# A change to a kernel

A Trainium2 kernel in raw Bass. Each change is traced through the code before it is run; then its result is given, and at the end why.

## The inputs

From the reference program:

~~~python
kernel_name = 'mk_seq_preln_d2_jaxref_r8_71c4a5'
~~~

The reference program's inputs, by name, type and shape:

~~~text
L0_attn_hidden_states: float32 [4, 512, 256]
L0_attn_W_in: float32 [4384, 256]
L0_attn_conv_w: float32 [2304, 4]
L0_attn_conv_b: float32 [2304]
L0_attn_dt_bias: float32 [32]
L0_attn_A_log: float32 [32]
L0_attn_D_param: float32 [32]
L0_attn_norm_w: float32 [2048]
L0_attn_W_out: float32 [256, 2048]
L0_ffn_w1: float32 [704, 256]
L0_ffn_w2: float32 [704, 256]
L0_ffn_w3: float32 [256, 704]
L1_attn_W_qkv: float32 [256, 768]
L1_attn_W_o: float32 [256, 256]
L1_ffn_gate_w: float32 [64, 256]
L1_ffn_e_bias: float32 [64]
L1_ffn_w1: float32 [64, 128, 256]
L1_ffn_w2: float32 [64, 256, 128]
L1_ffn_shared_up_w: float32 [512, 256]
L1_ffn_shared_down_w: float32 [256, 512]
~~~

## The kernel

This version passes the check below. Parts that the changes do not touch are left out, as marked.

~~~python
from contextlib import ExitStack
import numpy as np
import concourse.bass as bass
from concourse import mybir
ALU = mybir.AluOpType
ACT = mybir.ActivationFunctionType
AX = mybir.AxisListType
F32 = mybir.dt.float32
F16 = mybir.dt.float16
BF16 = mybir.dt.bfloat16
U32 = mybir.dt.uint32
P = 128
B, L, D = 4, 512, 256
T = L // P
KD = D // P
NTOK = B * L
H, HP, N = 32, 64, 128
INTER = H * HP
TAPS = 4
XS, BC, CC, DTC = INTER, 2 * INTER, 2 * INTER + N, 2 * INTER + 2 * N
PROJ = DTC + H
CT = (INTER + 2 * N) // P
G = 4
GH = H // G
GF = INTER // G
GK = GF // P
UNITS = T * G
# ... lines 28 to 34 left out
AQ = 4
AGROUPS = [(t, q) for half in range(2) for t in range(T) for q in range(half * 2, half * 2 + 2)]
AUNITS = [(g, t, q * AQ + h, T // (t + 1) or 1) for g, (t, q) in enumerate(AGROUPS)
# ... lines 38 to 41 left out
SH = 512
ST = SH // P
# ... lines 44 to 56 left out
        self.sem, self.step, self.per_row, self.start = sem, step, per_row, start
        self.total = 0
    def inc(self, instruction):
        self.total += 1
        instruction.then_inc(self.sem, self.step)
# ... lines 62 to 64 left out
    def upto(self, k, b=0):
        value = (self.start + k + b * self.per_row) * self.step
        assert value > 0
        return value
# ... lines 69 to 86 left out
def build(nc, a, per_row):
    with ExitStack() as ctx:
        signals = {}
        def sb(name, shape, dt=F32):
            return ctx.enter_context(nc.sbuf_tensor(name, shape, dt))
        def signal(name, step=1, start=0):
            s = Signal(ctx.enter_context(nc.semaphore(name)), step, per_row.get(name, 0), start)
            signals[name] = s
            return s
# ... lines 96 to 101 stand in the diff
        small = {}
        for group, fields in (("consts", CONSTS), ("params", PARAMS)):
            whole = small[group] = sb(group, [P, sum(fields.values())])
            first = 0
            for name, width in fields.items():
                small[name] = whole[:, first:first + width]
                first += width
        convw = small["convw"].rearrange("p (c t) -> p c t", c=CT)
        convb, dtb, expA, dpar, normw = (small[n] for n in ("convb", "dtb", "alog", "dpar", "normw"))
        gw = small["gw"].rearrange("p (k e) -> p k e", k=KD)
        ebias, ident, ones, iota8, iota64 = (small[n] for n in ("ebias", "ident", "ones", "iota8", "iota64"))
        upto_ = small["upto"]
        before = small["before"]
        slot0 = small["slot0"]
        noslot = small["noslot"]
        sum0 = small["sum0"]
        tokid, eps = small["tokid"], small["eps"]
# ... lines 119 to 121 left out
        identb = sb("identb", [P, P], BF16)
# ... lines 123 to 126 left out
        xb = sb("xb", [P, T, D])
# ... lines 128 to 137 left out
        pool_a = joint[:, KD * PROJ:KD * PROJ + T * INTER]
        pool_b = sb("pool_b", [P, T * INTER])
        pool_c = sb("pool_c", [P, 8192])
        def carve(buf, at, n, dt=F32):
            ap = buf[:, at:at + n]
            return ap if dt == F32 else ap.bitcast(dt)
        xdt = [carve(pool_a, i * 2048, 2048).rearrange("p (t f) -> p t f", t=T) for i in range(2)]
        Lx = carve(pool_a, 4096, 1024).rearrange("p (h i) -> p h i", h=GH)
# ... lines 146 to 153 stand in the diff
        sx = carve(pool_b, 6656, GF)
        dbuf = [carve(pool_b, 7168 + i * 512, 512) for i in range(2)]
        szT = [carve(pool_c, i * 2048, 2048).rearrange("p (c n) -> p c n", c=T) for i in range(2)]
        conv = [carve(pool_c, 4096 + i * 512, 512) for i in range(2)]
        xsf = [carve(pool_c, 5120 + i * 512, 512) for i in range(2)]
        gs = [carve(pool_c, 6144 + i * 512, 512) for i in range(2)]
        g2 = carve(pool_c, 7168, 512)
        ssqT = carve(pool_c, 7680, 512)
# ... lines 162 to 164 left out
        v_dt = sb("v_dt", [P, T, H])
        u_dt = sb("u_dt", [P, T, H])
        l_dt = sb("l_dt", [P, T, H])
# ... lines 168 to 176 stand in the diff
        ys_, yo = xn[:, 0:2, :].rearrange("p t n -> p (t n)"), xn[:, 2:4, :].rearrange("p t n -> p (t n)")
        pob = sb("pob", [P, T, D])
        h_hi = carve(pool_c, 0, 512, F16).rearrange("p (k n) -> p k n", k=KD)
        h_lo = carve(pool_c, 512, 512, F16).rearrange("p (k n) -> p k n", k=KD)
        sg = [carve(pool_c, 1024 + i * 512, 512) for i in range(2)]
        hid = [carve(pool_c, 2048 + i * 512, 512) for i in range(2)]
        hh = carve(pool_c, 3072, FT * 256, F16).rearrange("p (f n) -> p f n", f=FT)
        hl = carve(pool_c, 3072 + FT * 256, FT * 256, F16).rearrange("p (f n) -> p f n", f=FT)
        qks = carve(pool_a, 0, AH * L, BF16).rearrange("p (h s n) -> p h s n", s=2, h=AH)
        qs, ks = qks[:, :, 0], qks[:, :, 1]
        parts = [carve(pool_b, i * 1536, 1536, BF16).rearrange("p (s n) -> p s n", s=6) for i in range(2)]
        rest = [carve(pool_b, 3072 + i * L, L) for i in range(2)]
        vt = carve(pool_b, 4096, T * AH * AV).rearrange("p (t h n) -> p t h n", t=T, h=AH)
        pT = [carve(pool_c, at, 512) for at in (0, 512, 1024, 3840, 4352, 4864, 5376, 6144)]
        oT = [carve(pool_c, 3584 + i * P, P) for i in range(2)]
        yat = carve(pool_c, 1536, T * D).rearrange("p (t n) -> p t n", t=T)
        yT = carve(pool_c, 2560, KD * L).rearrange("p (k n) -> p k n", k=KD)
        wq = carve(pool_c, 6144, KD * D).rearrange("p (k n) -> p k n", k=KD)
        wk = carve(pool_c, 6656, KD * D).rearrange("p (k n) -> p k n", k=KD)
        wv = carve(pool_c, 7168, KD * D).rearrange("p (k n) -> p k n", k=KD)
        wo = carve(pool_c, 7680, KD * D).rearrange("p (k n) -> p k n", k=KD)
# ... lines 198 to 232 left out
        in_pool_c = pool_c.shape[1] // (BLOCK_T * D)
        part_sum = [[carve(pool_c, n * BLOCK_T * D, BLOCK_T * D) if n < in_pool_c
# ... lines 235 to 241 left out
        pro_act = signal("pro_act")
# ... lines 243 to 245 left out
        x_loaded = signal("x_loaded", 16)
        late_loaded = signal("late_loaded", 16)
        xnext_loaded = signal("xnext_loaded", 16)
        stored = signal("stored", 16, start=1)
        dstep = signal("dstep")
        settled = signal("settled")
        pstep = signal("pstep")
        ln_stats, ln_rstd, ln_xn, ln_T, ln_done = (signal(n) for n in ("ln_stats", "ln_rstd", "ln_xn", "ln_T", "ln_done"))
        h_lo_done = signal("h_lo_done")
# ... lines 255 to 262 stand in the diff
        g_ready, g_sq, ssq_mm, ssq_read, out_mm, po_read = (signal(n) for n in ("g_ready", "g_sq", "ssq_mm", "ssq_read", "out_mm", "po_read"))
        ms_mm, ms_ready, rms_rstd = signal("ms_mm"), signal("ms_ready"), signal("rms_rstd")
# ... lines 265 to 268 left out
        s_mm, max_done, mp_done, mT_mm, mrow_done, sT_mm, exp_done, pv_mm, oT_done, o_mm, o_done = (
            signal(n) for n in ("s_mm", "max_done", "mp_done", "mT_mm", "mrow_done", "sT_mm", "exp_done", "pv_mm", "oT_done", "o_mm", "o_done"))
        yT_mm, yT_done, wo_mm = (signal(n) for n in ("yT_mm", "yT_done", "wo_mm"))
        lg_mm, sc_ready, su_mm, sr_ready, hs_ready, sd_mm = (signal(n) for n in ("lg_mm", "sc_ready", "su_mm", "sr_ready", "hs_ready", "sd_mm"))
# ... lines 273 to 280 left out
        sums_loaded = [signal(f"sums_loaded{i}", 16) for i in range(BLOCKS)]
        pair_sum, final_sum = signal("pair_sum"), signal("final_sum")
# ... lines 283 to 289 stand in the diff
        VALUES_BEHIND = 2
        of_group = [[n for n, u in enumerate(AUNITS) if u[0] == g] for g in range(len(AGROUPS))]
        for g in range(len(AGROUPS) + 2):
            ahead = of_group[g] if g < len(AGROUPS) else []
            behind = of_group[g - 2] if g >= 2 else []
            turns = max(len(ahead), len(behind))
            for i in range(turns):
                if i < len(ahead):
                    attention_steps.append(("max", ahead[i]))
# ... lines 299 to 302 left out
        for g in range(len(AGROUPS)):
            last = of_group[g][-1] + VALUES_BEHIND
            i = attention_steps.index(("exp", last)) + 1 if last < len(AUNITS) else len(attention_steps)
# ... lines 306 to 321 left out
        def ahead_of(s):
# ... lines 323 to 325 left out
            x, z, turn = ([(kind, g, j) for j in range(GK)] for kind in "xzT")
# ... lines 327 to 330 left out
        for s in range(FIRST, LAST):
            if s == FIRST + 1:
                ring.append(tile_tb)
            for part in ahead_of(s):
                ring += part
# ... lines 336 to 340 left out
        def nth(kind, g, j):
            if kind == "x":
                return 2 + GK * g + j if g >= 0 else j
            return GK * g + j if kind == "z" else GK * g + j
        def decayed(u):
            return u - (u + T - 1) // T
        def grown(u):
# ... lines 348 to 355 stand in the diff
        def tile_count(b, n, t):
            return T * place(b, n) + t + 1
        def pair_count(b, n, p):
            return 2 * place(b, n) + p + 1
        def turned_bank(b, n, p_):
            return pb[3] if (b, n, p_) == (B - 1, 3, 1) else pb[p_]
        def logit_bank(b, p_):
            return pb[2 if p_ is None else 1 + p_]
        def position_bank(b, p_):
            return pb[5 if p_ is None else 1 + p_]
        def up_bank(b, f):
            return pb[f % 2 + (4 if b == B - 1 else 0)]
        def sum_bank(b, p_):
            return pb[p_ + (6 if b == B - 1 else 0)]
        def tiles_of(p_):
            return (0, T) if p_ is None else (2 * p_, 2 * p_ + 2)
        def nth_half(p_):
            return 1 if p_ is None else p_ + 1
        def norm_out(n):
            return {1: pob, 3: xrow}.get(n, xn)
        def norm_in(n):
            return pob if n == 0 else xb
# ... lines 378 to 392 left out
        def _(sp):
            def rows_of(x, b):
                return x.rearrange("b (t p) d -> b p t d", p=P)[b]
            xnext_loaded.inc(sp.dma_start(pob[:, :, :], rows_of(a["x"], 0)))
            for name in ("consts", "params"):
                w_small_loaded.inc(sp.dma_start(small[name][:, :], a[name]))
            for dst, src in ffn_loads:
                w_ffn_loaded.inc(sp.dma_start(dst, src))
            for lo, hi in ((INTER, PROJ), (0, INTER)):
                w_in_loaded[lo == 0].inc(sp.dma_start(win[:, :, lo:hi], a["win"][:, :, lo:hi]))
            w_out_loaded.inc(sp.dma_start(wout[:, :, :], a["wout"]))
            w1v = a["w1m"].rearrange("(h q) p k i -> q p h (k i)", h=2)
            w2v = a["w2m"].rearrange("(h q) i n -> q i h n", h=2)
            def load_weights(group):
                for n in range(PAIRS):
                    if load_group[n] == group:
                        wm_loaded[group].inc(sp.dma_start(w1m[n].rearrange("p e k i -> p e (k i)"), w1v[n]))
                        wm_loaded[group].inc(sp.dma_start(w2m[n], w2v[n]))
            def load_tokens(n):
# ... lines 412 to 420 stand in the diff
                    load_weights(0)
                sp.wait_ge(ln_xn.sem, ln_xn.upto(tile_count(b, 1, T - 1)))
                for dst, src in row_loads:
                    late_loaded.inc(sp.dma_start(dst, src))
                if b + 1 < B:
                    sp.wait_ge(ln_T.sem, ln_T.upto(pair_count(b, 1, 1)))
                    xnext_loaded.inc(sp.dma_start(pob[:, :, :], rows_of(a["x"], b + 1)))
                for half in range(2):
                    sp.wait_ge(part3.sem, part3.upto(2 * half + 2, b))
                    for i, (qp, kp) in enumerate(zip(QPARTS, KPARTS)):
                        r0, kp = BROWS + i * AD, kp + 3
                        stacked[half].inc(sp.dma_start(qks[r0:r0 + AD, half * 8:half * 8 + 8],
                                                       parts[half][:, qp:kp + 1:kp - qp, :]))
            b = B - 1
            sp.wait_ge(out_mm.sem, out_mm.upto(UNITS, b))
            sp.wait_ge(down_mm.sem, down_mm.upto(T, b))
            sp.wait_ge(v_mm.sem, v_mm.upto(T, b))
            load_weights(1)
            sp.wait_ge(pv_mm.sem, pv_mm.upto(len(AGROUPS), b))
            sp.wait_ge(wo_mm.sem, wo_mm.upto(2, b))
            load_weights(2)
            sp.wait_ge(slots_ready.sem, slots_ready.upto(2, b))
            load_weights(3)
            sp.wait_ge(sd_mm.sem, sd_mm.upto(1, b))
            sp.wait_ge(scattered.sem, scattered.upto(T * TOPK * B))
            for n in range(WB):
                load_tokens(n)
            for n in range(WB, PAIRS):
                sp.wait_ge(ys_ready.sem, ys_ready.upto(n - WB + 1))
                sp.wait_ge(target_ready.sem, target_ready.upto(n - WB + 1))
                load_tokens(n)
            for i in range(PAIRS - SETS, PAIRS):
                wait_added(sp, i)
# ... lines 454 to 456 left out
            for g in range(BLOCKS):
                sp.wait_ge(final_sum.sem, g + 1)
                out_stored.inc(sp.dma_start(out[g], part_sum[g][0]))
            sp.wait_ge(out_stored.sem, 16 * BLOCKS)
        @block.scalar
        def _(act):
            sa = nc.scalar
# ... lines 464 to 466 left out
            def at(s, k):
                act.wait_ge(s.sem, s.upto(k, b))
# ... lines 469 to 471 left out
            def warm(func):
                warmed.append(func)
                sa.activation(warm_out[0:1, len(warmed) - 1:len(warmed)], eps[0:1, 0:1], func)
            warmed = []
            def norm_copy(n, p_):
                dst = {1: h_hi, 3: routers[b].xnT}.get(n, xnT)
                act.wait_ge(ln_T.sem, ln_T.upto(pair_count(b, n, p_)))
                ln_done.inc(sa.activation(dst[:, :, p_ * 2 * P:(p_ + 1) * 2 * P], turned_bank(b, n, p_)[:, :].rearrange("p (k n) -> p k n", k=KD), ACT.Copy))
            def step_logs():
                at(dt_abs, 1)
                dt_log.inc(sa.activation(l_dt[:, :, :], u_dt[:, :, :], ACT.Exp, scale=-1.0))
                at(dt_log, 1)
                dt_log.inc(sa.activation(l_dt[:, :, :], l_dt[:, :, :], ACT.Ln, bias=1.0))
            def step_decays():
                at(a_ready, 1)
                dec_ready.inc(sa.activation(X[:, :, 0, :], a_[:, :, :], ACT.Exp))
                at(dec_mm, 1)
# ... lines 489 to 498 stand in the diff
            def tap(tile):
                i = nth(*tile)
# ... lines 501 to 504 left out
                tap3.inc(sa.activation(conv[i % 2], bank_of(tile)[:, :], ACT.Identity, scale=convw[:, ci, 3:4], bias=convb[:, ci:ci + 1]))
            def silu(tile):
# ... lines 507 to 512 left out
                silu_done.inc(sa.activation(dst, conv[i % 2], ACT.Silu))
            def skip_term(tile):
# ... lines 515 to 519 left out
                xD_ready.inc(sa.activation(xD[g % 2][:, :, j * P:(j + 1) * P], xsf[i % 2].rearrange("p (c n) -> p c n", c=T),
# ... lines 521 to 541 left out
            def turned_b():
                at(xT_mm, 1)
                btok_ready.inc(sa.activation(btok[:, :, :], bank_of(tile_tb)[:, :].rearrange("p (t n) -> p t n", t=T), ACT.Copy))
            def squares(w):
# ... lines 546 to 548 left out
                g_sq.inc(sa.activation(g2, gs[w % 2], ACT.Square))
            def read_squares(p_):
                at(ssq_mm, T * (G - 1) + 2 * p_ + 2)
                cols = slice(p_ * 2 * P, (p_ + 1) * 2 * P)
                ssq_read.inc(sa.activation(ssqT[:, cols], pb[5][:, cols], ACT.Copy))
            def mixer_steps():
                for s in range(LAST + 1):
# ... lines 556 to 561 left out
                        turned(tile)
                    for tile in early + late:
                        if tile[0] == "x":
# ... lines 565 to 575 stand in the diff
                            skip_term(tile)
                    for tile in last:
                        turned(tile)
                read_squares(1)
            def ffn():
# ... lines 581 to 583 left out
                for f in range(FT):
# ... lines 585 to 587 left out
                    sig_done.inc(sa.activation(sg[f % 2], pb[2 + f % 2][:, :], ACT.Sigmoid))
                    at(hid_done, f + 1)
                    hh_done.inc(sa.activation(hh[:, f, :], hid[f % 2], ACT.Copy))
            def qkv():
                for p_ in range(2):
                    norm_copy(2, p_)
                for m in range(5):
                    if m < 4:
                        at(qk_mm, m + 1)
                        part1.inc(sa.activation(parts[m // 2][:, m % 2 * 3, :], pb[2 + m][:, :], ACT.Copy, scale=1.0 if m % 2 else AD ** -0.5))
# ... lines 598 to 666 left out
                def m(part, *args):
                    if coming is not None:
                        row(coming)
                        part(*args)
# ... lines 671 to 755 left out
        def _(pe):
            mm = nc.tensor.matmul
            def transpose(out, in_, size=P):
                return nc.tensor.transpose(out, in_, ident[0:size, 0:size])
# ... lines 760 to 762 left out
            def at(s, k):
                pe.wait_ge(s.sem, s.upto(k, b))
# ... lines 765 to 775 left out
            def step_products():
                for t in range(T):
                    for k in range(KD):
                        last = mm(pb[5][:, t * H:(t + 1) * H], xnT[:, k, t * P:(t + 1) * P], win[:, k, DTC:DTC + H],
                                  start=(k == 0), stop=(k == KD - 1))
                dt_mm.inc(last)
            def step_sums():
                at(a_ready, 1)
                for s, m in enumerate((upto_, ones)):
                    last = mm(pb[5][:, 2 * P + s * T * H:2 * P + (s + 1) * T * H], m[:, :], a_[:, :, :].rearrange("p t h -> p (t h)"),
# ... lines 786 to 799 stand in the diff
                    last = mm(pb[3][:, c * P:(c + 1) * P], BT[:, c * P:(c + 1) * P], CTm[:, c * P:(c + 1) * P], start=True, stop=True)
                cb_mm.inc(last)
# ... lines 802 to 812 left out
            def project_in(tile):
                kind, g, j = tile
                bank = take_bank(tile)
                col = (BC, CC)[j] if g < 0 else (XS if kind == "x" else 0) + g * GF + j * P
                for k in range(KD):
                    last = mm(bank[:, :], win[:, k, col:col + P], xnT[:, k, :], start=(k == 0), stop=(k == KD - 1))
                (proj_mm if kind == "x" else gate_mm).inc(last)
            def turn_in(tile):
                _, g, j = tile
                bank = take_bank(tile)
                i = 0 if g < 0 else nth("x", g, j)
                at(silu_done, i + 1)
                src = BT[:, :] if g < 0 else xsf[i % 2]
# ... lines 826 to 850 stand in the diff
                at(xdt_ready, GK * (g + 1))
                if u >= 1:
                    at(yd_read, u)
                for h in range(GH):
                    e, j = h % 2, h // 2
                    last = mm(pb[2][e * HP:(e + 1) * HP, j * P:(j + 1) * P], xdt[g % 2][:, c, h * HP:(h + 1) * HP], M[u % 2][:, h, :],
                              start=True, stop=True)
                yd_mm.inc(last)
            def from_state(u):
                c = u % T
                at(S_ready, grown(u))
                for j in range(GK):
                    last = mm(pb[3][:, j * P:(j + 1) * P], S[:, j * P:(j + 1) * P], CTm[:, c * P:(c + 1) * P], start=True, stop=True)
                yo_mm.inc(last)
            def to_state(u):
                at(xde_ready, grown(u) + 1)
                if u >= 1:
                    at(yo_read, decayed(u + 1))
                ds_mm.inc(mm(pb[3][:, :], btok[:, u % T, :], xde[u % 2], start=True, stop=True))
            def out_part(w):
                c, g = w % T, w // T
                at(g_ready, w + 1)
                for j in range(GK):
                    last = mm(pb[6 + c // 2][:, (c % 2) * D:(c % 2 + 1) * D], gs[w % 2][:, j * P:(j + 1) * P], wout[:, g * GK + j, :],
                              start=(g == 0 and j == 0 and c % 2 == 0), stop=(g == G - 1 and j == GK - 1), skip_group_check=True)
                out_mm.inc(last)
            def sum_squares(w):
# ... lines 878 to 881 left out
                if w == UNITS - 2:
                    at(ssq_read, 1)
                for j in range(GK):
                    last = mm(pb[5][j * 32:(j + 1) * 32, c * P:(c + 1) * P], ones[:, 0:32], g2[:, j * P:(j + 1) * P],
                              start=(g == 0 and c == 0), stop=(g == G - 1), skip_group_check=True)
# ... lines 887 to 893 stand in the diff
                    t = 2 * p_ + i
                    last = mm(pb[p_][:, i:i + 1], ssqT[:, t * P:(t + 1) * P], selcol[:, :], start=True, stop=True)
                ms_mm.inc(last)
# ... lines 897 to 905 stand in the diff
                        within(s)
                        if s % T:
# ... lines 908 to 915 stand in the diff
                    if s < UNITS and s % T < T - 1:
# ... lines 917 to 924 stand in the diff
                        mean_squares(0)
                mean_squares(1)
            def ffn():
# ... lines 928 to 931 left out
                for f in range(FT + 2):
                    if f < FT:
                        for side, w in enumerate((w1q, w2q)):
                            if f >= 2:
                                at(hid_done, f - 1)
                            for k in range(KD):
                                for part in (h_hi, h_lo):
                                    last = mm(pb[2 + 2 * side + f % 2][:, :], w[:, k, f * P:(f + 1) * P], part[:, k, :],
                                              start=(k == 0 and part is h_hi), stop=(k == KD - 1 and part is h_lo))
                            up_mm.inc(last)
                    if f >= 2:
                        at(hh_done, f - 1)
                        at(hl_done, f - 1)
                        for t in range(T):
                            for part in (hh, hl):
# ... lines 947 to 950 left out
            def qkv():
# ... lines 952 to 955 left out
                for m in range(4):
                    half, w = m // 2, (wq, wk)[m % 2]
# ... lines 958 to 988 left out
            def transposed_scores(n):
                g, t, h0, nh = AUNITS[n]
                w = (t + 1) * P
                bank = pb[(2, 3, 6)[n % 3]]
# ... lines 993 to 1002 left out
            def weighted_values(g):
# ... lines 1004 to 1008 left out
                if g == 1 and b + 1 < B:
                    pe.wait_ge(dec_ready.sem, dec_ready.upto(3, b + 1))
# ... lines 1011 to 1057 left out
            def router_logits(p_=None):
                lo, hi = tiles_of(p_)
                pe.wait_ge(ln_done.sem, ln_done.upto(pair_count(b, 3, hi // 2 - 1)))
                for t in range(lo, hi):
                    for k in range(KD):
                        last = mm(logit_bank(b, p_)[:, t * E:(t + 1) * E], routers[b].xnT[:, k, t * P:(t + 1) * P], gw[:, k, :],
                                  start=(k == 0), stop=(k == KD - 1))
                lg_mm.inc(last)
            def shared_up(f):
# ... lines 1067 to 1070 left out
                for k in range(KD):
                    last = mm(up_bank(b, f)[:, :], su[:, k, f * P:(f + 1) * P], routers[b].xnT[:, k, :], start=(k == 0), stop=(k == KD - 1))
                su_mm.inc(last)
            def shared_down(p_):
                if p_ == 0:
                    at(hs_ready, ST)
                for t in range(2 * p_, 2 * p_ + 2):
                    for f in range(ST):
                        last = mm(sum_bank(b, p_)[:, (t % 2) * D:(t % 2 + 1) * D], hs[:, f, t * P:(t + 1) * P], sd[:, f, :],
                                  start=(f == 0), stop=(f == ST - 1))
                if p_ == 1:
                    sd_mm.inc(last)
# ... lines 1083 to 1090 stand in the diff
                    last = mm(out, ones[:, :], cum[:, i, :], start=False, stop=True)
                pos_mm.inc(last)
            def finish():
# ... lines 1094 to 1099 left out
                for f in range(ST):
# ... lines 1101 to 1105 left out
            def between(done, coming):
                def r(part, *args):
                    if done is not None:
                        row(done)
                        part(*args)
                def m(part, *args):
                    if coming is not None:
                        row(coming)
                        part(*args)
# ... lines 1115 to 1118 left out
                m(project_in, tile_c)
                r(norm_T, 3, 0)
                m(project_in, ("x", 0, 0))
# ... lines 1122 to 1127 stand in the diff
                m(turn_in, ("T", 0, 0))
                r(shared_up, 2)
                m(products_bc)
# ... lines 1131 to 1134 left out
                r(shared_down, 0)
                m(turn_in, ("T", 0, 2))
                m(project_in, ("x", 0, 3))
# ... lines 1138 to 1147 stand in the diff
                norm_T(0, p_)
            pe.wait_ge(pro_act.sem, 2)
            pro_pe.inc(mm(pb[7][:, 0:3], ones[:, :], absum, start=True, stop=True))
# ... lines 1151 to 1156 left out
            for r in range(B):
                coming = r + 1 if r + 1 < B else None
# ... lines 1159 to 1162 left out
                if coming is not None:
# ... lines 1164 to 1213 left out
        def _(dve):
# ... lines 1215 to 1218 left out
            def at(s, k):
                dve.wait_ge(s.sem, s.upto(k, b))
# ... lines 1221 to 1223 left out
            def link(ins):
                dstep.inc(ins)
                dve.wait_ge(dstep.sem, dstep.last())
# ... lines 1227 to 1241 left out
            def heads(x, n=GH, width=HP):
                return x.unsqueeze(2).to_broadcast([P, n, width])
            def step_sizes():
                at(dt_mm, 1)
                link(v.tensor_tensor(v_dt[:, :, :], pb[5][:, 0:T * H].rearrange("p (t h) -> p t h", t=T),
                                     dtb[:, :].unsqueeze(1).to_broadcast([P, T, H]), ALU.add))
                dt_abs.inc(v.scalar_tensor_tensor(out=u_dt[:, :, :], in0=v_dt[:, :, :], scalar=-1.0, in1=v_dt[:, :, :],
                                                  op0=ALU.mult, op1=ALU.max))
            def step_exponents():
                at(dt_log, 2)
                link(v.scalar_tensor_tensor(out=dt_[:, :, :], in0=v_dt[:, :, :], scalar=0.0, in1=l_dt[:, :, :], op0=ALU.max, op1=ALU.add))
                a_ready.inc(v.scalar_tensor_tensor(out=a_[:, :, :], in0=dt_[:, :, :], scalar=-1.0,
                                                   in1=expA[:, :].unsqueeze(1).to_broadcast([P, T, H]), op0=ALU.mult, op1=ALU.mult))
            def convolve(tile):
# ... lines 1256 to 1258 left out
                cv, bank = conv[i % 2], bank_of(tile)
                for n in (1, 2, 3):
                    ins = v.scalar_tensor_tensor(out=cv[:, n:L], in0=bank[:, 0:L - n], scalar=convw[:, ci, TAPS - 1 - n:TAPS - n],
                                                 in1=cv[:, n:L], op0=ALU.mult, op1=ALU.add)
                    if n < 3:
                        link(ins)
# ... lines 1265 to 1276 stand in the diff
                at(xD_ready, GK * (g + 1))
                if u >= 1:
                    at(g_ready, u)
# ... lines 1280 to 1287 stand in the diff
                    at(y_sum, decayed(u) + 1)
                else:
                    at(yd_read, u + 1)
                at(gate_done, GK * (g + 1))
# ... lines 1292 to 1294 left out
                g_ready.inc(v.tensor_tensor(gs[u % 2], ys_, szT[g % 2][:, c, :], ALU.mult))
            def grow_state(u):
                at(ds_mm, grown(u) + 1)
                if u % T == 0:
                    S_ready.inc(v.tensor_copy(S, pb[3][:, :]))
                else:
                    at(sx_ready, scaled(u) + 1)
                    S_ready.inc(v.tensor_tensor(S, pb[3][:, :], sx, ALU.add))
            def mean_of_squares(p_):
                at(ms_mm, p_ + 1)
                ms_ready.inc(v.tensor_scalar(msv[:, 2 * p_:2 * p_ + 2], pb[p_][:, 0:2], 1.0 / INTER, EPS, ALU.mult, ALU.add))
            def add_mixer(p_):
                at(rms_rstd, p_ + 1)
                at(out_mm, T * (G - 1) + 2 * p_ + 2)
# ... lines 1309 to 1519 left out
                def m(part, *args):
                    if coming is not None:
                        row(coming)
                        part(*args)
# ... lines 1524 to 1543 left out
            v.memset(power[:, :], -0.5)
            pro_dve.inc(v.memset(cum[:, 0, :], 0.0))
            dve.wait_ge(xnext_loaded.sem, 16)
# ... lines 1547 to 1561 stand in the diff
            v.tensor_copy(maskTb[:, :], masks[:, P:2 * P])
            dve.wait_ge(pro_pe.sem, 1)
            pro_dve.inc(v.tensor_scalar(thr, pb[7][:, 0:3], 1.0 / (FF * D), 1e-8, ALU.mult, ALU.add))
            dve.wait_ge(pro_dve.sem, 3)
            pro_dve.inc(v.tensor_scalar(nthr, thr, -0.5, None, ALU.mult))
            dve.wait_ge(pro_dve.sem, 4)
            pro_dve.inc(v.tensor_scalar(thr, thr, 0.5, None, ALU.mult))
# ... lines 1569 to 1573 left out
            for i in range(3):
                last = v.scalar_tensor_tensor(out=wt[i], in0=wf[i], scalar=thr[:, i:i + 1], in1=low[i], op0=ALU.is_gt, op1=ALU.subtract)
# ... lines 1576 to 1579 left out
            for r in range(B):
                coming = r + 1 if r + 1 < B else None
# ... lines 1582 to 1620 left out
            for g in range(BLOCKS):
# ... lines 1622 to 1626 left out
                pair_sum.inc(v.tensor_tensor(parts_[0], parts_[0], parts_[2], ALU.add))
                dve.wait_ge(pair_sum.sem, pair_sum.last())
                final_sum.inc(v.tensor_tensor(parts_[0], parts_[0], parts_[4], ALU.add))
        @block.gpsimd
        def _(pool):
            p = nc.gpsimd
            b = 0
            def at(s, k):
                pool.wait_ge(s.sem, s.upto(k, b))
# ... lines 1636 to 1638 left out
            def link(ins):
                pstep.inc(ins)
                pool.wait_ge(pstep.sem, pstep.last())
                settle(pool)
            def norm_rstd(n, tiles=range(T)):
                for t in tiles:
                    pool.wait_ge(ln_stats.sem, ln_stats.upto(tile_count(b, n, t)))
                    settle(pool)
                    link(p.tensor_scalar(vare[:, t:t + 1], mv[:, t, 1:2], 1.0, EPS, ALU.mult, ALU.add))
                    ln_rstd.inc(p.tensor_tensor(rstd[:, t:t + 1], vare[:, t:t + 1], power[:, 0:1], ALU.pow))
# ... lines 1649 to 1663 stand in the diff
                                                   xrow[:, t, :], None))
            def chunk_products(u, half):
                c, hs_ = u % T, slice(half * 4, half * 4 + 4)
                at(L_ready, 2 * u + half + 1)
                M_ready.inc(p.tensor_tensor(M[u % 2][:, hs_, :], Lx[:, hs_, :],
                                            cbm[:, c * P:(c + 1) * P].unsqueeze(1).to_broadcast([P, 4, P]), ALU.mult))
            def add_halves(u):
                if u >= 0 and u % T:
                    at(yd_read, u + 1)
                    at(yo_read, decayed(u) + 1)
                    y_sum.inc(p.tensor_tensor(ys_, ys_, yo, ALU.add))
            def mixer_steps(done):
                at(dec_ready, 3)
                at(cbm_ready, 1)
                here = b
                for s in range(-1, UNITS):
                    c, g = s % T, s // T
                    if s >= 0 and 0 < c < T - 1:
                        at(S_ready, grown(s))
                        sx_ready.inc(p.tensor_tensor(by_head(sx), by_head(S),
                                                     dec[:, c * H + g * GH:c * H + (g + 1) * GH].unsqueeze(2).to_broadcast([P, GH, HP]), ALU.mult))
# ... lines 1685 to 1715 left out
            def maxima_parts(g):
# ... lines 1717 to 1724 left out
                link(p.tensor_tensor(mrest[:, :], m, mp[:, :, 0], ALU.subtract))
                link(p.tensor_copy(mp[:, :, 1], mrest[:, :]))
                mp_done.inc(p.tensor_tensor(mp[:, :, 2], mrest[:, :], mp[:, :, 1], ALU.subtract))
# ... lines 1728 to 1732 left out
            pool.wait_ge(x_loaded.sem, 16)
            scattered.inc(pool.dma_start(xslot[1:1 + E * CAP, :].rearrange("(k p) w -> p k w", p=P),
                                         xrow[:, 0:1, :].to_broadcast([P, E * CAP // P, XW])))
            r0 = NTOK
            for i in range(SETS):
                n = (rows // P + SETS - 1 - i) // SETS
# ... lines 1739 to 1745 stand in the diff
                coming = r + 1 if r + 1 < B else None
                row(r)
                mixer_steps(r - 1 if r else None)
# ... lines 1749 to 1751 left out
                if coming is not None:
                    row(coming)
                    norm_rstd(0)
                    row(r)
                for g in range(len(AGROUPS)):
# ... lines 1757 to 1763 stand in the diff
            for p_ in range(2):
                at(slots_ready, p_ + 1)
                at(w_ready, p_ + 1)
# ... lines 1767 to 1769 left out
            pool.wait_ge(stored.sem, stored.upto(B))
            for i in range(-SETS, 0):
                wait_added(pool, i)
            for i in range(PAIRS):
# ... lines 1774 to 1778 left out
                added[i % SETS].inc(p.indirect_dma_start(acc, bass.IndirectOffsetOnAxis(ap=target[i % WB][:, :], axis=0), ys[i % WB], None,
                                                      compute_op=ALU.add))
        return {n: (s.total - s.start) // B for n, s in signals.items()}
def constants():
    r = np.arange(P)
    upto = (r[:, None] <= r[None, :]).astype(np.float32)
# ... lines 1785 to 1855 left out
~~~

## The check

Each version is built for the chip and then run in the instruction-level simulator with its race detector on. The run must end, and the outputs must be finite and agree with the reference within bounds. A version can fail by a data race, a semaphore race, a deadlock, NaN or inf, wrong values, a read of memory that it has not written, or a refusal by the build. The simulator fills memory that was never written with NaN and refuses most reads of bytes that still belong to an earlier tile.

## Change 1, to the kernel above

~~~diff
--- before.py
+++ after.py
@@ -96,6 +96,8 @@
         pb = [ctx.enter_context(nc.psum_tensor(f"bank{i}", [P, 512], F32)) for i in range(8)]
         xslot = nc.dram_tensor("xslot", (1 + E * CAP + T * TOPK * P, XW), F32).ap()
         acc = nc.dram_tensor("acc", (SUMS * (NTOK + CAP), D), F32).ap()
+        dA_rows = nc.dram_tensor("dA_rows", (T, H, P), F32).ap()
+        dec_rows = nc.dram_tensor("dec_rows", (T, 2, H // 2, P), F32).ap()
         joint = sb("joint", [P, KD * PROJ + T * INTER])
         win = joint[:, 0:KD * PROJ].rearrange("p (k n) -> p k n", k=KD)
         wout = sb("wout", [P, INTER // P, D])
@@ -146,8 +148,6 @@
         M = [carve(pool_a, 5120 + i * 1024, 1024).rearrange("p (h i) -> p h i", h=GH) for i in range(2)]
         cbm = carve(pool_a, 7168, L)
         X = carve(pool_c, 6656, 2 * T * H).rearrange("p (t q h) -> p t q h", t=T, q=2)
-        xrest = carve(pool_c, 6912, 2 * T * H).rearrange("p (t q h) -> p t q h", t=T, q=2)
-        dparts = carve(pool_c, 7168, 3 * T * H, BF16).rearrange("p (t q s h) -> p t q s h", t=T, q=2, s=3)
         xD = [carve(pool_b, i * 2048, 2048).rearrange("p (c n) -> p c n", c=T) for i in range(2)]
         xde = [carve(pool_b, 5120 + i * 512, 512) for i in range(2)]
         S = carve(pool_b, 6144, GF)
@@ -168,9 +168,9 @@
         dt_ = sb("dt_", [P, T, H])
         a_ = sb("a_", [P, T, H])
         dec = sb("dec", [P, T * H])
-        rowsT = sb("rowsT", [3 * H, 2 * T, P], BF16)
-        ident3 = sb("ident3", [3 * H, H], BF16)
-        identrep = sb("identrep", [P, 4, P])
+        rowsT = sb("rowsT", [2 * H, T * P])
+        dA_late = sb("dA_late", [P, 4 * P])
+        dA = [[carve(pool_a, 7680, 4 * P), dA_late[:, :]], [carve(pool_b, 4096 + i * 4 * P, 4 * P) for i in range(2)]]
         dcol = sb("dcol", [P, INTER // P])
         selcol = sb("selcol", [P, 1])
         quant = sb("quant", [P, 9])
@@ -255,8 +255,11 @@
         dt_mm, dt_abs, dt_log, a_ready, dec_mm, dec_ready = (signal(n) for n in ("dt_mm", "dt_abs", "dt_log", "a_ready", "dec_mm", "dec_ready"))
         proj_mm, tap3, conv_done, silu_done, gate_mm, gate_done, xT_mm, xdt_ready, xD_ready = (
             signal(n) for n in ("proj_mm", "tap3", "conv_done", "silu_done", "gate_mm", "gate_done", "xT_mm", "xdt_ready", "xD_ready"))
-        dp_ready, rowsT_mm, rows_ready, cb_mm, cbm_ready = (signal(n) for n in ("dp_ready", "rowsT_mm", "rows_ready", "cb_mm", "cbm_ready"))
-        bc_mm, L_ready, M_ready, dbuf_ready = (signal(n) for n in ("bc_mm", "L_ready", "M_ready", "dbuf_ready"))
+        dA_first, rowsT_mm, rows_ready, ident_mm, cb_mm, cbm_ready = (
+            signal(n) for n in ("dA_first", "rowsT_mm", "rows_ready", "ident_mm", "cb_mm", "cbm_ready"))
+        L_ready, M_ready = signal("L_ready"), signal("M_ready")
+        rows_stored = signal("rows_stored", 16)
+        dA_loaded, dec_loaded = ([signal(f"{n}{i}", 16) for i in range(2)] for n in ("dA_loaded", "dec_loaded"))
         xde_ready, sx_ready, btok_ready = (signal(n) for n in ("xde_ready", "sx_ready", "btok_ready"))
         yd_mm, yo_mm, ds_mm, yd_read, yo_read, S_ready = (signal(n) for n in ("yd_mm", "yo_mm", "ds_mm", "yd_read", "yo_read", "S_ready"))
         y_sum = signal("y_sum")
@@ -283,7 +286,7 @@
         out_stored = signal("out_stored", 16)
         PRO_DVE = 7
         block = ctx.enter_context(nc.Block())
-        rowsT_wide = rowsT[:, 0:4, :].rearrange("p n i -> p (n i)")
+        unread = small["consts"][:, 0:2 * P].bitcast(BF16)
         def settle(eng):
             eng.sem_inc(settled.sem, 1)
         attention_steps = []
@@ -348,8 +351,10 @@
             return u - u // T
         def scaled(u):
             return 2 * (u // T) + min(max(u % T - 1, 0), 2)
-        def bc_count(u, part):
-            return 2 * u + decayed(u) + part + 1
+        def nth_dA(u):
+            return 2 * (u // 2 + 1)
+        def nth_dec(u):
+            return 2 * (decayed(u) // 2 + 1)
         down_bank = (0, 6, 7, 1)
         def place(b, n):
             return (0 if b == 0 else 4 * b - 1) if n == 0 else 4 * b + (n if n < 3 else 4 if b + 1 < B else 3)
@@ -412,9 +417,51 @@
                 for h in range(2):
                     r0 = 1 + (h * PAIRS + n) * CAP
                     xd_loaded[n % WB].inc(sp.dma_start(xd[n % WB][h * CAP:(h + 1) * CAP, :], xslot[r0:r0 + CAP, :]))
-            for b in range(B):
+            def store_rows(b):
+                if b > 0:
+                    for i in range(2):
+                        sp.wait_ge(dA_loaded[i].sem, dA_loaded[i].upto(UNITS, b - 1))
+                        sp.wait_ge(dec_loaded[i].sem, dec_loaded[i].upto(UNITS - G, b - 1))
+                sp.wait_ge(rows_ready.sem, rows_ready.upto(1, b))
+                rows_stored.inc(sp.dma_start(dA_rows.rearrange("t h k -> h t k"), rowsT[0:H, :].rearrange("h (t k) -> h t k", t=T)))
+                for e in range(2):
+                    rows_stored.inc(sp.dma_start(dec_rows[:, e].rearrange("t h k -> h t k"),
+                                                 rowsT[H + e:2 * H:2, :].rearrange("h (t k) -> h t k", t=T)))
+                sp.wait_ge(rows_stored.sem, rows_stored.upto(3, b))
+            def load_dA(b, u):
+                c, g = u % T, u // T
+                if u >= 2:
+                    sp.wait_ge(L_ready.sem, L_ready.upto(2 * (u - 2) + 2, b))
+                elif b > 0 and u == 0:
+                    sp.wait_ge(sT_mm.sem, sT_mm.upto(len(AUNITS), b - 1))
+                elif b > 0:
+                    sp.wait_ge(hs_ready.sem, hs_ready.upto(ST, b - 1))
+                else:
+                    sp.wait_ge(pro_act.sem, 2)
+                for half in range(2):
+                    h = g * GH + half * 4
+                    dA_loaded[u % 2].inc(sp.dma_start(dA[u % 2][half], dA_rows[c:c + 1, h:h + 4, :].rearrange("o h k -> o (h k)").to_broadcast([P, 4 * P])))
+            def load_dec(b, u):
+                c, g, n = u % T, u // T, decayed(u)
+                if n >= 2:
+                    sp.wait_ge(yo_read.sem, yo_read.upto(n - 1, b))
+                elif b > 0:
+                    sp.wait_ge(sd_mm.sem, sd_mm.upto(1, b - 1))
+                for e in range(2):
+                    dec_loaded[n % 2].inc(sp.dma_start(dbuf[n % 2][e * HP:(e + 1) * HP, :],
+                                                       dec_rows[c:c + 1, e, g * GK:(g + 1) * GK, :].rearrange("o h k -> o (h k)").to_broadcast([HP, GK * P])))
+            def load_x(b):
                 sp.wait_ge(stored.sem, stored.upto(0, b))
                 x_loaded.inc(sp.dma_start(xb[:, :, :], rows_of(a["x"], b)))
+            load_x(0)
+            for b in range(B):
+                store_rows(b)
+                for u in range(UNITS):
+                    load_dA(b, u)
+                    if u % T:
+                        load_dec(b, u)
+                    if u == T and b > 0:
+                        load_x(b)
                 if b + 1 == B:
                     sp.wait_ge(proj_mm.sem, proj_mm.upto(CT, b))
                     sp.wait_ge(gate_mm.sem, gate_mm.upto(INTER // P, b))
@@ -489,10 +536,8 @@
                 dec_ready.inc(sa.activation(X[:, :, 1, :], pb[5][:, 2 * P:2 * P + T * H].rearrange("p (t h) -> p t h", t=T), ACT.Exp))
                 dec_ready.inc(sa.activation(dec[:, :], pb[5][:, 2 * P + T * H:2 * P + 2 * T * H], ACT.Exp))
             def read_rows():
-                for half in range(2):
-                    at(rowsT_mm, half + 1)
-                    rows_ready.inc(sa.activation(rowsT[:, half * 4:half * 4 + 4, :].rearrange("p n i -> p (n i)"),
-                                                 pb[4 + half][0:3 * H, :], ACT.Copy))
+                at(rowsT_mm, 1)
+                rows_ready.inc(sa.activation(rowsT[:, :], pb[4][0:2 * H, :], ACT.Copy))
             def read_products_bc():
                 at(cb_mm, 1)
                 cbm_ready.inc(sa.activation(cbm, pb[3][:, :], ACT.Copy))
@@ -565,11 +610,6 @@
                             tap(tile)
                         else:
                             gate(tile)
-                    if s + 1 < UNITS and (s + 1) % T:
-                        at(bc_mm, bc_count(s + 1, 2))
-                        if s >= 2:
-                            at(yo_read, decayed(s))
-                        dbuf_ready.inc(sa.activation(dbuf[(s + 1) % 2], pb[4][:, :], ACT.Copy))
                     for tile in early + late:
                         if tile[0] == "x":
                             silu(tile)
@@ -786,14 +826,16 @@
                               start=True, stop=True)
                 dec_mm.inc(last)
             def step_rows():
-                at(dp_ready, 1)
+                at(dA_first, 1)
                 at(dec_ready, 3)
                 for t in range(T):
-                    for q in range(2):
-                        last = mm(pb[4 + t // 2][0:3 * H, ((t % 2) * 2 + q) * P:((t % 2) * 2 + q + 1) * P],
-                                  dparts[:, t, q].rearrange("p s h -> p (s h)"), identb[:, :], start=True, stop=True)
-                    if t % 2:
-                        rowsT_mm.inc(last)
+                    last = transpose(pb[4][0:2 * H, t * P:(t + 1) * P], X[:, t].rearrange("p q h -> p (q h)"))
+                rowsT_mm.inc(last)
+            def unit_matrices():
+                at(rows_ready, 1)
+                for i in range(4):
+                    last = mm(pb[4][:, i * P:(i + 1) * P], identb[:, :], identb[:, :], start=True, stop=True)
+                ident_mm.inc(last)
             def products_bc():
                 at(silu_done, 2)
                 for c in range(T):
@@ -826,25 +868,6 @@
                 for t in range(T):
                     last = transpose(bank[:, t * P:(t + 1) * P], src[:, t * P:(t + 1) * P])
                 xT_mm.inc(last)
-            def broadcast(u, part):
-                c, g = u % T, u // T
-                if part == 0:
-                    if u == 0:
-                        at(rows_ready, 2)
-                    else:
-                        at(L_ready, 2 * u)
-                        if u % T != 1:
-                            at(dbuf_ready, decayed(u))
-                else:
-                    at(L_ready, 2 * u + part)
-                for i in range(4 if part < 2 else GH):
-                    w = ident3[:, g * GH + part % 2 * 4 + i:g * GH + part % 2 * 4 + i + 1]
-                    if part < 2:
-                        last = mm(pb[4][:, i * P:(i + 1) * P], w.to_broadcast([3 * H, P]), rowsT[:, 2 * c, :], start=True, stop=True)
-                    else:
-                        last = mm(pb[4][i % 2 * HP:(i % 2 + 1) * HP, i // 2 * P:(i // 2 + 1) * P], w.to_broadcast([3 * H, HP]),
-                                  rowsT[:, 2 * c + 1, :], start=True, stop=True)
-                bc_mm.inc(last)
             def within(u):
                 c, g = u % T, u // T
                 at(M_ready, 2 * u + 2)
@@ -887,7 +910,7 @@
                 ssq_mm.inc(last)
             def stay_awake(times, bank):
                 for _ in range(times):
-                    mm(bank[:, :], identb[0:3 * H, :], rowsT_wide, start=True, stop=True)
+                    mm(bank[:, :], identb[:, :], unread, start=True, stop=True)
             def mean_squares(p_):
                 at(ssq_read, p_ + 1)
                 for i in range(2):
@@ -897,9 +920,6 @@
             def mixer_steps():
                 for s in range(LAST + 1):
                     first, early, late, last_ = ahead_of(s)
-                    ahead = s + 1 < UNITS
-                    if ahead:
-                        broadcast(s + 1, 0)
                     for tile in first:
                         turn_in(tile)
                     if s < UNITS:
@@ -908,8 +928,6 @@
                             from_state(s)
                     for tile in early:
                         project_in(tile)
-                    if ahead:
-                        broadcast(s + 1, 1)
                     if s >= 1:
                         out_part(s - 1)
                         sum_squares(s - 1)
@@ -917,8 +935,6 @@
                         to_state(s)
                     for tile in late:
                         project_in(tile)
-                    if ahead and (s + 1) % T:
-                        broadcast(s + 1, 2)
                     for tile in last_:
                         turn_in(tile)
                     if s == LAST - 1:
@@ -1083,8 +1099,6 @@
             def positions(coming, p_=None):
                 lo, hi = tiles_of(p_)
                 at(cum_ready, nth_half(p_))
-                if coming is not None:
-                    pe.wait_ge(rows_ready.sem, rows_ready.upto(2, coming))
                 for i in range(lo, hi):
                     out = position_bank(b, p_)[:, i * E:(i + 1) * E]
                     mm(out, before[:, :], routers[b].sel[:, i, :], start=True, stop=False)
@@ -1122,6 +1136,7 @@
                 r(norm_T, 3, 1)
                 r(router_logits)
                 m(project_in, ("x", 0, 1))
+                m(unit_matrices)
                 m(turn_in, tile_tb)
                 r(shared_up, 0)
                 r(shared_up, 1)
@@ -1138,10 +1153,8 @@
                 r(shared_down, 1)
                 m(project_in, ("z", 0, 1))
                 r(positions, coming)
-                m(broadcast, 0, 0)
                 m(turn_in, ("T", 0, 3))
                 m(project_in, ("z", 0, 2))
-                m(broadcast, 0, 1)
                 m(project_in, ("z", 0, 3))
             pe.wait_ge(w_small_loaded.sem, 32)
             for p_ in range(2):
@@ -1265,12 +1278,15 @@
                     else:
                         conv_done.inc(ins)
             def decays(u, half):
-                at(bc_mm, bc_count(u, half))
-                if u >= 1:
-                    at(M_ready, 2 * u)
-                    at(xde_ready, grown(u))
-                L_ready.inc(v.tensor_tensor_scan(Lx[:, half * 4:half * 4 + 4, :].rearrange("p h i -> p (h i)"), pb[4][:, :],
-                                                 identrep[:, :, :].rearrange("p h i -> p (h i)"), 0.0, ALU.mult, ALU.add))
+                if u == 0:
+                    at(ident_mm, 1)
+                if half == 0:
+                    at(dA_loaded[u % 2], nth_dA(u))
+                    if u >= 1:
+                        at(M_ready, 2 * u)
+                        at(xde_ready, grown(u))
+                L_ready.inc(v.tensor_tensor_scan(Lx[:, half * 4:half * 4 + 4, :].rearrange("p h i -> p (h i)"), dA[u % 2][half],
+                                                 pb[4][:, :], 0.0, ALU.mult, ALU.add))
             def halves_of_y(u):
                 c, g = u % T, u // T
                 at(yd_mm, u + 1)
@@ -1280,8 +1296,8 @@
                 yd_read.inc(v.tensor_tensor(ys_, pb[2][:, :], xD[g % 2][:, c, :], ALU.add))
                 if c > 0:
                     at(yo_mm, decayed(u) + 1)
-                    at(dbuf_ready, decayed(u) + 1)
-                    yo_read.inc(v.tensor_tensor(yo, pb[3][:, :], dbuf[u % 2], ALU.mult))
+                    at(dec_loaded[decayed(u) % 2], nth_dec(u))
+                    yo_read.inc(v.tensor_tensor(yo, pb[3][:, :], dbuf[decayed(u) % 2], ALU.mult))
             def gated(u):
                 c, g = u % T, u // T
                 if c > 0:
@@ -1547,15 +1563,12 @@
             norm(0)
             v.memset(xrow[:, 0, 0:XW - 1], 0.0)
             v.tensor_copy(identb[:, :], ident[:, :])
-            v.tensor_copy(identrep[:, :, :], ident[:, :].unsqueeze(1).to_broadcast([P, 4, P]))
             v.tensor_copy(xrow[:, 0, XW - 1:XW], small["empty"])
             for i in range(SETS):
                 v.tensor_scalar(sum_at[:, i:i + 1], sum0[:, 0:1], float(2 * i * (NTOK + CAP)), None, ALU.add)
             for e in range(2):
                 v.tensor_copy(dcol[e * HP:(e + 1) * HP, :], dpar[e * HP:(e + 1) * HP, e:H:2])
-            v.tensor_reduce(selcol[:, :], ident[:, 0:P:32], AX.X, ALU.add)
-            for i in range(3):
-                last = v.tensor_copy(ident3[i * H:(i + 1) * H, :], ident[i * H:(i + 1) * H, i * H:(i + 1) * H])
+            last = v.tensor_reduce(selcol[:, :], ident[:, 0:P:32], AX.X, ALU.add)
             pro_dve.inc(last)
             dve.wait_ge(w_ffn_loaded.sem, 16 * len(ffn_loads))
             v.tensor_copy(maskb[:, :], masks[:, 0:P])
@@ -1649,15 +1662,10 @@
                     pool.wait_ge(ln_rstd.sem, ln_rstd.last())
             def by_head(x):
                 return x.rearrange("p (h w) -> p h w", h=GH)
-            def step_parts():
-                at(dec_ready, 2)
+            def first_dA():
+                at(dec_ready, 1)
                 settle(pool)
-                link(p.memset(X[0:1, :, 0, :], 0.0))
-                link(p.tensor_copy(dparts[:, :, :, 0, :], X))
-                link(p.tensor_tensor(xrest, X, dparts[:, :, :, 0, :], ALU.subtract))
-                link(p.tensor_copy(dparts[:, :, :, 1, :], xrest))
-                dp_ready.inc(p.tensor_tensor(dparts[:, :, :, 2, :], xrest, dparts[:, :, :, 1, :], ALU.subtract))
-                at(dp_ready, 1)
+                dA_first.inc(p.memset(X[0:1, :, 0, :], 0.0))
             def scatter(t, k):
                 settle(pool)
                 scattered.inc(p.indirect_dma_start(xslot, bass.IndirectOffsetOnAxis(ap=slots[:, t, k:k + 1], axis=0),
@@ -1739,7 +1747,7 @@
                 added[i].inc(pool.dma_start(acc[r0:r0 + n * P, :].rearrange("(k p) w -> p k w", p=P),
                                             xrow[:, 0:1, 0:D].to_broadcast([P, n, D])))
                 r0 += n * P
-            step_parts()
+            first_dA()
             pool.wait_ge(w_out_loaded.sem, 16)
             pro_pool.inc(p.tensor_tensor(wout[:, :, :], wout[:, :, :], normw[:, :].unsqueeze(2).to_broadcast([P, INTER // P, D]), ALU.mult))
             for r in range(B):
@@ -1757,7 +1765,7 @@
                     maxima_parts(g)
                     if g == 3 and coming is not None:
                         row(coming)
-                        step_parts()
+                        first_dA()
                         row(r)
                 norm_rstd(3)
             at(scattered, 0)
~~~

### Trace

1. The diff, in order.
- DRAM `dA_rows` (T,H,P) and `dec_rows` (T,2,H/2,P) appear; `xrest` and `dparts` go.
- `rowsT` becomes fp32 [64, 512]; `ident3` and `identrep` go; `dA_late` and the four `dA` pieces appear (pool_a 7680, `dA_late`, pool_b 4096 and 4608).
- Signals: `dp_ready`, `bc_mm`, `dbuf_ready` go; `dA_first`, `ident_mm`, `rows_stored`, two `dA_loaded`, two `dec_loaded` come.
- `unread` replaces `rowsT_wide`; `nth_dA` and `nth_dec` replace `bc_count`.
- SP: `store_rows`, `load_dA`, `load_dec`; `load_x` moves to u == T for b > 0.
- ACT: one row read; the `dbuf` copy is gone.
- PE: transposes into pb[4], `unit_matrices`; `broadcast` and one wait in `positions` are gone.
- DVE: scan operands swapped, `dbuf` indexed by `decayed(u)`; prologue copies gone.
- Pool: `first_dA` replaces `step_parts`.

2. Space and overlap. SBUF: old `rowsT` 8*128*2 = 2048 bytes, `identrep` 2048, `ident3` 64; new `rowsT` 2048, `dA_late` 2048. Net is 64 bytes less. In pool_a, `cbm` ends at 7168+512 = 7680, so `dA[0][0]` fills 7680 to 8192, the end of T*INTER. In pool_b, `xD` ends at 4096 and `xde` starts at 5120, so `dA[1]` fits exactly.

3. Is the row data right? `X[:, t]` flattens to 64 columns, q then h. The transpose writes `pb[4][0:64, t*128..]`, four tiles in one 2 KiB bank. Rows 0..31 are exp(a), rows 32..63 the cumulative decay. `rowsT[H + e:2 * H:2]` gives 32+e, 34+e, ..., 16 rows, matching `dec_rows[:, e]`. For unit u=5, c=1 and g=1: `dA` takes heads 8..11 and 12..15; `dec` takes pairs 4..7 for each e, placed at partitions e*64, column block j. `from_state` writes channel block j, with head 2j+e on those partitions. These agree. The strided partition source is a DMA operand stepping in dim 0; the one-row dim-0 rule in the Trainium skill's SBUF page is stated for compute engines.

4. Is the scan the same recurrence? Before, data0 was the broadcast decay in pb[4] and data1 the identity. Now data0 is `dA[u % 2][half]` and data1 is pb[4], filled by four `identb` by `identb` products, hence four identities. Token 0 of each tile is zeroed by `p.memset(X[0:1, :, 0, :], 0.0)`, so each head restarts. The instruction has one PSUM input and one SBUF input, which meets the one-PSUM-input limit of the Trainium skill's PSUM page.

5. Can `first_dA` race? It waits `dec_ready` 1, which is the ACT write of q=0. ACT may still write q=1, other columns. PE waits both `dA_first` 1 and `dec_ready` 3 before reading X. The bytes are disjoint, and no reader comes early.

6. `dA` counts. u=0 and u=1 need 2 DMAs on their own semaphores: `nth_dA` = 2*(0+1) = 2. u=7: 2*(3+1) = 8, the fourth pair on semaphore 1. u=15: 16, equal to `UNITS` in `store_rows`. The load for u waits `L_ready` 2(u-2)+2, so both scans of u-2 have read the slot and waited its full count. No later increment can stand in for an earlier one.

7. `dec` counts. `decayed` of 1, 2, 3, 5 is 0, 1, 2, 3; the last, u=15, is 15-18//4 = 11. Pair n goes to slot n%2; `nth_dec` for n=11 is 2*6 = 12 = `UNITS - G`. The load of n waits `yo_read` n-1, the read of n-2. The read now uses `dbuf[decayed(u) % 2]`, the same index as the load.

8. Row reuse. DRAM rows for b are written only after all loads of b-1 arrived, and loads start after `rows_stored` 3 of that row. ACT rewriting `rowsT` for b+1 has no direct wait on `rows_stored`, so is the DMA read finished? `L_ready` follows `dA_loaded`, which follows SP's `rows_stored` wait; the next row's work follows the previous mixer on DVE and PE. Closed by that chain.

9. Can pb[4] be overwritten while it holds identities? `unit_matrices` waits `rows_ready` 1, so ACT has read the transposed rows. Then in `between`, with a coming row, shared up and down use pb[0] and pb[1], logits pb[2], positions pb[5], `products_bc` pb[3]. Mixer steps use 2, 3, 5, 6, 7. The banks of the projection ring (`take_bank`, `bank_of`) are left out. `ffn` writes pb[4] only after the mixer's normalised output, past the last scan.

10. The dropped wait in `positions` guarded the second half of the old rows in pb[5]. Rows no longer use pb[5]; its step sums were read by `dec_ready` 3, already awaited in `step_rows`.

11. First loads of a row. For b > 0, u=0 waits every `sT_mm`; `qks` fills pool_a and earlier score products precede on in-order PE. u=1 waits `hs_ready`, past the `vt` reads; `load_dec` 0 waits `sd_mm`. For b=0, `store_rows` first waits `rows_ready`, and `load_dA` waits `pro_act` 2; which prologue scratch sits in those pool ranges is left out. `dbuf` has no further wait of its own at b=0, but follows those on SP.

12. Can SP block the kernel? Of SP's loads, `decays(0)` waits only for the u=0 load, which needs `sT_mm`; the u=1 load needs `hs_ready`, which does not need mixer unit 1. `load_x` at u=4 comes after the wait for `L_ready` 6 and then `stored` of row b-1. `norm_in(0)` is `pob`, so `xb` is not needed to begin row b. Row 0 uses the early `load_x(0)`, which precedes Pool's `x_loaded` wait. Later SP work, from `ln_xn` on, lies after the mixer anyway. No cycle appears in printed lines.

13. Removed ACT waits. The block with `bc_mm` and `yo_read` went with the `dbuf` write it guarded. Whether `silu` or `skip_term` leaned on it is in lines left out. On PE, `within` still waits `M_ready`, `from_state` waits `S_ready`, `to_state` waits `yo_read`. On DVE, the half-0 waits also cover half 1, being earlier in program order with the same thresholds.

14. `stay_awake` now reads the first 256 constant columns as 512 bf16 columns. PE waits `w_small_loaded` 32 first; the result is scratch, as before. Those columns are loaded data, never unwritten memory.

15. Weighing: no fault follows from the printed lines. The riskiest new access is the DMA into pool areas shared with attention and the prologue, closed by `sT_mm`, `hs_ready`, `sd_mm` and, at row 0, `rows_ready` with `pro_act`. A race through left-out scratch or a lost indirect order is the residual risk. The forecast is a pass.

Verdict before the run: it passes the check (chance of passing: 75 in 100).

### Result

The version passed the check.

## Why change 1 passed

A near version deadlocked:

~~~text
DeadlockException: Deadlock detected!
simulate(): machine quiescent with 21 timeline(s) still parked — deadlock:
  core 0 I-11489: parked on SemWait { wait: SyncWait { sync_type: semaphore, id: 129, ant_name: Some("tap3"), wait_mode: sem_ge_imm, wait_value: Some(2), wait_reg: None }, receive_overhead_ns: 7 }
  core 0 I-15441: parked on SemWait { wait: SyncWait { sync_type: semaphore, id: 109, ant_name: Some("x_loaded"), wait_mode: sem_ge_imm, wait_value: Some(16), wait_reg: None }, receive_overhead_ns: 8 }
[cut]
~~~

From that version to this one:

~~~diff
--- before.py
+++ after.py
@@ -451,4 +451,8 @@
                     dec_loaded[n % 2].inc(sp.dma_start(dbuf[n % 2][e * HP:(e + 1) * HP, :],
                                                        dec_rows[c:c + 1, e, g * GK:(g + 1) * GK, :].rearrange("o h k -> o (h k)").to_broadcast([HP, GK * P])))
+            def load_x(b):
+                sp.wait_ge(stored.sem, stored.upto(0, b))
+                x_loaded.inc(sp.dma_start(xb[:, :, :], rows_of(a["x"], b)))
+            load_x(0)
             for b in range(B):
                 store_rows(b)
@@ -457,7 +461,6 @@
                     if u % T:
                         load_dec(b, u)
-                    if u == T:
-                        sp.wait_ge(stored.sem, stored.upto(0, b))
-                        x_loaded.inc(sp.dma_start(xb[:, :, :], rows_of(a["x"], b)))
+                    if u == T and b > 0:
+                        load_x(b)
                 if b + 1 == B:
                     sp.wait_ge(proj_mm.sem, proj_mm.upto(CT, b))
~~~

The fragile point is SP's order at row 0. Pool's prologue runs `pool.wait_ge(x_loaded.sem, 16)` before `first_dA()`. SP's `store_rows(0)` waits for `rows_ready`, which ACT raises in `read_rows` after `rowsT_mm`. PE raises that in `step_rows` only after `at(dA_first, 1)`, the signal from Pool's `first_dA`. So the first `x` load must be issued before `store_rows(0)`, and `load_x(0)` ahead of the row loop does that.

The near version issued it at `u == T`, behind `store_rows(0)` and the loads of units 0 to 4. SP waited for `rows_ready`, and through ACT and PE for Pool, while Pool waited for SP's load. The message's `x_loaded` wait for 16 is likely Pool's, since no engine is named; the `tap3` wait for 2 is likely downstream. The other 19 parked timelines are not shown.

For `b > 0`, Pool's prologue wait is past, so the load may stay at unit 4. The rule, that a wait holds every later instruction of its engine's stream and the chain of waits must have no cycle, is inferred from the code, and the reported deadlock agrees with it. Chip behaviour was not run.

The trace in hindsight. The forecast was right. Step 12 decided it: it places `load_x(0)` before Pool's `x_loaded` wait, but never follows `first_dA` through `rows_ready` back to SP, so the cycle it excludes is not spelled out. Step 15 ranks pool-area DMAs riskiest instead.

Step 9 is false where it says "Mixer steps use 2, 3, 5, 6, 7": `mean_squares`, called there, also writes `pb[0]` and `pb[1]`. Its finding on pb[4] is unaffected.

Steps 9, 11 and 13 rest partly on left-out lines (projection banks, prologue scratch, `silu`). The pass settles those doubts for the simulated run, not for the chip.

To carry over. When a load is moved behind new waits on one queue, follow each of those waits back, for the first row separately, to see whether any producer first needs that load.
